# Moving one one-hot table's bf16 split from TensorE to VectorE, giving one one-hot round back to VectorE, and retuning the interleaving tables

A Trainium2 kernel in raw Bass, reviewed for correctness before it was run.

## The reference

~~~python
import numpy as np
import jax
import jax.numpy as jnp
def _softmax(x, axis=-1):
    return jax.nn.softmax(x, axis=axis)
def _gelu(x):
    return jax.nn.gelu(x, approximate=True)
def _silu(x):
    return jax.nn.silu(x)
def _sigmoid(x):
    return jax.nn.sigmoid(x)
def _layernorm(x, axis=-1, eps=1e-05):
    m = jnp.mean(x, axis=axis, keepdims=True)
    v = jnp.var(x, axis=axis, keepdims=True)
    return (x - m) / jnp.sqrt(v + eps)
def _scatter_add(tgt, idx, src, axis=0):
    return tgt.at[idx].add(src)
def _segment_sum(src, seg, n):
    return jax.ops.segment_sum(src, seg, n)
kernel_name = 'mk_dlrm_tower_d1_rec_r8_ed173d'
def setup_inputs(seed: int=0):
    np.random.seed(seed)
    _w = jnp.asarray
    def _rec_inputs():
        import jax
        import jax.numpy as jnp
        _tk = jax.random.key(seed)
        dense_ctx = jax.random.normal(jax.random.fold_in(_tk, 190), (512, 16), jnp.float32)
        ids = jnp.stack([jax.random.randint(jax.random.fold_in(_tk, 200 + f), (512,), 0, v, jnp.int32) for f, v in enumerate([12500, 1000, 12500, 1000, 12500, 1000, 1250, 12500, 1250, 1000, 1250, 125000, 12500, 1250, 125000, 12500, 12500, 1000, 1250, 1000, 12500, 1000, 12500, 1000, 1000, 1250, 12500, 1250, 1250, 1000, 125000, 125000, 12500, 12500, 1250, 125000, 125000, 1250, 1000, 1250])], axis=1)
        tbl_0 = 0.05 * jax.random.normal(jax.random.fold_in(_tk, 500 + 0), (12500, 32), jnp.float32)
        tbl_1 = 0.05 * jax.random.normal(jax.random.fold_in(_tk, 500 + 1), (1000, 32), jnp.float32)
        tbl_2 = 0.05 * jax.random.normal(jax.random.fold_in(_tk, 500 + 2), (12500, 32), jnp.float32)
        tbl_3 = 0.05 * jax.random.normal(jax.random.fold_in(_tk, 500 + 3), (1000, 32), jnp.float32)
        tbl_4 = 0.05 * jax.random.normal(jax.random.fold_in(_tk, 500 + 4), (12500, 32), jnp.float32)
        tbl_5 = 0.05 * jax.random.normal(jax.random.fold_in(_tk, 500 + 5), (1000, 32), jnp.float32)
        tbl_6 = 0.05 * jax.random.normal(jax.random.fold_in(_tk, 500 + 6), (1250, 32), jnp.float32)
        tbl_7 = 0.05 * jax.random.normal(jax.random.fold_in(_tk, 500 + 7), (12500, 32), jnp.float32)
        tbl_8 = 0.05 * jax.random.normal(jax.random.fold_in(_tk, 500 + 8), (1250, 32), jnp.float32)
        tbl_9 = 0.05 * jax.random.normal(jax.random.fold_in(_tk, 500 + 9), (1000, 32), jnp.float32)
        tbl_10 = 0.05 * jax.random.normal(jax.random.fold_in(_tk, 500 + 10), (1250, 32), jnp.float32)
        tbl_11 = 0.05 * jax.random.normal(jax.random.fold_in(_tk, 500 + 11), (125000, 32), jnp.float32)
        tbl_12 = 0.05 * jax.random.normal(jax.random.fold_in(_tk, 500 + 12), (12500, 32), jnp.float32)
        tbl_13 = 0.05 * jax.random.normal(jax.random.fold_in(_tk, 500 + 13), (1250, 32), jnp.float32)
        tbl_14 = 0.05 * jax.random.normal(jax.random.fold_in(_tk, 500 + 14), (125000, 32), jnp.float32)
        tbl_15 = 0.05 * jax.random.normal(jax.random.fold_in(_tk, 500 + 15), (12500, 32), jnp.float32)
        tbl_16 = 0.05 * jax.random.normal(jax.random.fold_in(_tk, 500 + 16), (12500, 32), jnp.float32)
        tbl_17 = 0.05 * jax.random.normal(jax.random.fold_in(_tk, 500 + 17), (1000, 32), jnp.float32)
        tbl_18 = 0.05 * jax.random.normal(jax.random.fold_in(_tk, 500 + 18), (1250, 32), jnp.float32)
        tbl_19 = 0.05 * jax.random.normal(jax.random.fold_in(_tk, 500 + 19), (1000, 32), jnp.float32)
        tbl_20 = 0.05 * jax.random.normal(jax.random.fold_in(_tk, 500 + 20), (12500, 32), jnp.float32)
        tbl_21 = 0.05 * jax.random.normal(jax.random.fold_in(_tk, 500 + 21), (1000, 32), jnp.float32)
        tbl_22 = 0.05 * jax.random.normal(jax.random.fold_in(_tk, 500 + 22), (12500, 32), jnp.float32)
        tbl_23 = 0.05 * jax.random.normal(jax.random.fold_in(_tk, 500 + 23), (1000, 32), jnp.float32)
        tbl_24 = 0.05 * jax.random.normal(jax.random.fold_in(_tk, 500 + 24), (1000, 32), jnp.float32)
        tbl_25 = 0.05 * jax.random.normal(jax.random.fold_in(_tk, 500 + 25), (1250, 32), jnp.float32)
        tbl_26 = 0.05 * jax.random.normal(jax.random.fold_in(_tk, 500 + 26), (12500, 32), jnp.float32)
        tbl_27 = 0.05 * jax.random.normal(jax.random.fold_in(_tk, 500 + 27), (1250, 32), jnp.float32)
        tbl_28 = 0.05 * jax.random.normal(jax.random.fold_in(_tk, 500 + 28), (1250, 32), jnp.float32)
        tbl_29 = 0.05 * jax.random.normal(jax.random.fold_in(_tk, 500 + 29), (1000, 32), jnp.float32)
        tbl_30 = 0.05 * jax.random.normal(jax.random.fold_in(_tk, 500 + 30), (125000, 32), jnp.float32)
        tbl_31 = 0.05 * jax.random.normal(jax.random.fold_in(_tk, 500 + 31), (125000, 32), jnp.float32)
        tbl_32 = 0.05 * jax.random.normal(jax.random.fold_in(_tk, 500 + 32), (12500, 32), jnp.float32)
        tbl_33 = 0.05 * jax.random.normal(jax.random.fold_in(_tk, 500 + 33), (12500, 32), jnp.float32)
        tbl_34 = 0.05 * jax.random.normal(jax.random.fold_in(_tk, 500 + 34), (1250, 32), jnp.float32)
        tbl_35 = 0.05 * jax.random.normal(jax.random.fold_in(_tk, 500 + 35), (125000, 32), jnp.float32)
        tbl_36 = 0.05 * jax.random.normal(jax.random.fold_in(_tk, 500 + 36), (125000, 32), jnp.float32)
        tbl_37 = 0.05 * jax.random.normal(jax.random.fold_in(_tk, 500 + 37), (1250, 32), jnp.float32)
        tbl_38 = 0.05 * jax.random.normal(jax.random.fold_in(_tk, 500 + 38), (1000, 32), jnp.float32)
        tbl_39 = 0.05 * jax.random.normal(jax.random.fold_in(_tk, 500 + 39), (1250, 32), jnp.float32)
        _rk = jax.random.fold_in(_tk, 7)
        W_top1 = 0.0354441 * jax.random.normal(jax.random.fold_in(_tk, 801), (796, 512), jnp.float32)
        W_top2 = 0.0441942 * jax.random.normal(jax.random.fold_in(_tk, 802), (512, 256), jnp.float32)
        W_top3 = 0.0625 * jax.random.normal(jax.random.fold_in(_tk, 803), (256, 1), jnp.float32)
        b_top1 = jnp.zeros((512,), jnp.float32)
        b_top2 = jnp.zeros((256,), jnp.float32)
        return (dense_ctx, ids, tbl_0, tbl_1, tbl_2, tbl_3, tbl_4, tbl_5, tbl_6, tbl_7, tbl_8, tbl_9, tbl_10, tbl_11, tbl_12, tbl_13, tbl_14, tbl_15, tbl_16, tbl_17, tbl_18, tbl_19, tbl_20, tbl_21, tbl_22, tbl_23, tbl_24, tbl_25, tbl_26, tbl_27, tbl_28, tbl_29, tbl_30, tbl_31, tbl_32, tbl_33, tbl_34, tbl_35, tbl_36, tbl_37, tbl_38, tbl_39, W_top1, b_top1, W_top2, b_top2, W_top3)
    dense_ctx, ids, tbl_0, tbl_1, tbl_2, tbl_3, tbl_4, tbl_5, tbl_6, tbl_7, tbl_8, tbl_9, tbl_10, tbl_11, tbl_12, tbl_13, tbl_14, tbl_15, tbl_16, tbl_17, tbl_18, tbl_19, tbl_20, tbl_21, tbl_22, tbl_23, tbl_24, tbl_25, tbl_26, tbl_27, tbl_28, tbl_29, tbl_30, tbl_31, tbl_32, tbl_33, tbl_34, tbl_35, tbl_36, tbl_37, tbl_38, tbl_39, W_top1, b_top1, W_top2, b_top2, W_top3 = _rec_inputs()
    def _L0_rec_setup():
        import jax, jax.numpy as jnp
        import numpy as np
        NUM_FIELDS = 40
        EMBED_DIM = 32
        BATCH = 512
        NUM_PAIRS = NUM_FIELDS * (NUM_FIELDS - 1) // 2
        key = jax.random.key(seed)
        k1, k2 = jax.random.split(key)
        inputs = jax.random.normal(k1, (BATCH, NUM_FIELDS, EMBED_DIM), dtype=jnp.float32)
        std = (2.0 / (EMBED_DIM + EMBED_DIM)) ** 0.5
        bilinear_matrices = jax.random.normal(k2, (NUM_PAIRS, EMBED_DIM, EMBED_DIM), dtype=jnp.float32) * std
        return {'inputs': inputs, 'bilinear_matrices': bilinear_matrices}
    _L0_rec_all = _L0_rec_setup()
    _L0_rec_in = {k: v for k, v in _L0_rec_all.items() if k in ('bilinear_matrices',)}
    del _L0_rec_all
    return {'dense_ctx': dense_ctx, 'ids': ids, 'tbl_0': tbl_0, 'tbl_1': tbl_1, 'tbl_2': tbl_2, 'tbl_3': tbl_3, 'tbl_4': tbl_4, 'tbl_5': tbl_5, 'tbl_6': tbl_6, 'tbl_7': tbl_7, 'tbl_8': tbl_8, 'tbl_9': tbl_9, 'tbl_10': tbl_10, 'tbl_11': tbl_11, 'tbl_12': tbl_12, 'tbl_13': tbl_13, 'tbl_14': tbl_14, 'tbl_15': tbl_15, 'tbl_16': tbl_16, 'tbl_17': tbl_17, 'tbl_18': tbl_18, 'tbl_19': tbl_19, 'tbl_20': tbl_20, 'tbl_21': tbl_21, 'tbl_22': tbl_22, 'tbl_23': tbl_23, 'tbl_24': tbl_24, 'tbl_25': tbl_25, 'tbl_26': tbl_26, 'tbl_27': tbl_27, 'tbl_28': tbl_28, 'tbl_29': tbl_29, 'tbl_30': tbl_30, 'tbl_31': tbl_31, 'tbl_32': tbl_32, 'tbl_33': tbl_33, 'tbl_34': tbl_34, 'tbl_35': tbl_35, 'tbl_36': tbl_36, 'tbl_37': tbl_37, 'tbl_38': tbl_38, 'tbl_39': tbl_39, 'W_top1': W_top1, 'b_top1': b_top1, 'W_top2': W_top2, 'b_top2': b_top2, 'W_top3': W_top3, 'L0_rec_bilinear_matrices': _L0_rec_in['bilinear_matrices']}
def reference(dense_ctx, ids, tbl_0, tbl_1, tbl_2, tbl_3, tbl_4, tbl_5, tbl_6, tbl_7, tbl_8, tbl_9, tbl_10, tbl_11, tbl_12, tbl_13, tbl_14, tbl_15, tbl_16, tbl_17, tbl_18, tbl_19, tbl_20, tbl_21, tbl_22, tbl_23, tbl_24, tbl_25, tbl_26, tbl_27, tbl_28, tbl_29, tbl_30, tbl_31, tbl_32, tbl_33, tbl_34, tbl_35, tbl_36, tbl_37, tbl_38, tbl_39, W_top1, b_top1, W_top2, b_top2, W_top3, L0_rec_bilinear_matrices):
    import jax
    import jax.numpy as jnp
    def _L0_rec_ref(inputs, bilinear_matrices):
        import jax, jax.numpy as jnp
        import numpy as np
        NUM_FIELDS = 40
        EMBED_DIM = 32
        BATCH = 512
        NUM_PAIRS = NUM_FIELDS * (NUM_FIELDS - 1) // 2
        num_fields = inputs.shape[1]
        iidx, jidx = jnp.triu_indices(num_fields, k=1)
        xi = inputs[:, iidx, :]
        xj = inputs[:, jidx, :]
        out = jnp.einsum('bpd,pde,bpe->bp', xi, bilinear_matrices, xj)
        return out
    e = jnp.stack([tbl_0[ids[:, 0]], tbl_1[ids[:, 1]], tbl_2[ids[:, 2]], tbl_3[ids[:, 3]], tbl_4[ids[:, 4]], tbl_5[ids[:, 5]], tbl_6[ids[:, 6]], tbl_7[ids[:, 7]], tbl_8[ids[:, 8]], tbl_9[ids[:, 9]], tbl_10[ids[:, 10]], tbl_11[ids[:, 11]], tbl_12[ids[:, 12]], tbl_13[ids[:, 13]], tbl_14[ids[:, 14]], tbl_15[ids[:, 15]], tbl_16[ids[:, 16]], tbl_17[ids[:, 17]], tbl_18[ids[:, 18]], tbl_19[ids[:, 19]], tbl_20[ids[:, 20]], tbl_21[ids[:, 21]], tbl_22[ids[:, 22]], tbl_23[ids[:, 23]], tbl_24[ids[:, 24]], tbl_25[ids[:, 25]], tbl_26[ids[:, 26]], tbl_27[ids[:, 27]], tbl_28[ids[:, 28]], tbl_29[ids[:, 29]], tbl_30[ids[:, 30]], tbl_31[ids[:, 31]], tbl_32[ids[:, 32]], tbl_33[ids[:, 33]], tbl_34[ids[:, 34]], tbl_35[ids[:, 35]], tbl_36[ids[:, 36]], tbl_37[ids[:, 37]], tbl_38[ids[:, 38]], tbl_39[ids[:, 39]]], axis=1)
    z = _L0_rec_ref(e, L0_rec_bilinear_matrices)
    z = z.reshape(z.shape[0], -1)
    h = jnp.concatenate([z, dense_ctx], axis=1)
    h = jnp.maximum(h @ W_top1 + b_top1, 0.0)
    h = jnp.maximum(h @ W_top2 + b_top2, 0.0)
    y = h @ W_top3
    return y
_drawn_inputs = setup_inputs
def setup_inputs(seed=0):
    import zlib
    import numpy as np
    out = dict(_drawn_inputs(seed))
    spreads = {'b_top1': (0.0, 0.1), 'b_top2': (0.0, 0.1)}
    factors = {'tbl_0': 3.545,
     'tbl_1': 3.496,
     'tbl_2': 3.452,
     'tbl_3': 2.998,
     'tbl_4': 3.186,
     'tbl_5': 3.057,
     'tbl_6': 3.445,
     'tbl_7': 3.457,
     'tbl_8': 2.914,
     'tbl_9': 3.097,
     'tbl_10': 3.108,
     'tbl_11': 3.366,
     'tbl_12': 2.848,
     'tbl_13': 3.184,
     'tbl_14': 3.05,
     'tbl_15': 3.273,
     'tbl_16': 3.224,
     'tbl_17': 3.118,
     'tbl_18': 3.545,
     'tbl_19': 3.353,
     'tbl_20': 2.893,
     'tbl_21': 3.4,
     'tbl_22': 3.086,
     'tbl_23': 3.026,
     'tbl_24': 3.35,
     'tbl_25': 3.405,
     'tbl_26': 3.024,
     'tbl_27': 3.334,
     'tbl_28': 3.02,
     'tbl_29': 3.127,
     'tbl_30': 3.025,
     'tbl_31': 2.921,
     'tbl_32': 3.287,
     'tbl_33': 3.074,
     'tbl_34': 3.175,
     'tbl_35': 3.076,
     'tbl_36': 3.409,
     'tbl_37': 3.197,
     'tbl_38': 3.402,
     'tbl_39': 3.211}
    for name, (base, spread) in spreads.items():
        noise = np.random.default_rng([zlib.crc32(name.encode()), seed]).standard_normal(out[name].shape)
        drawn = base * np.exp(spread * noise) if base else spread * noise
        out[name] = jnp.asarray(drawn.astype(out[name].dtype))
    for name, factor in factors.items():
        out[name] = (out[name] * factor).astype(out[name].dtype)
    return out
~~~

## The kernel before

This version passed the check below.

~~~python
from contextlib import ExitStack
import numpy as np
import concourse.bass as bass
from concourse import mybir
F32 = mybir.dt.float32
I32 = mybir.dt.int32
I16 = mybir.dt.int16
BF16 = mybir.dt.bfloat16
ALU = mybir.AluOpType
ACT = mybir.ActivationFunctionType
P = 128
BATCH, FIELDS, DIM, DENSE = 512, 40, 32, 16
BT = BATCH // P
G = P // DIM
GROUPS = FIELDS // G
COUPLES = GROUPS // 2
UNITS = GROUPS * GROUPS // 2
PER_BLOCK = DIM // G
BLOCKS = -(-UNITS // PER_BLOCK)
N1, N2 = 512, 256
M1, M2 = N1 // P, N2 // P
FIELD = [
    [1, 3, 5, 9], [17, 19, 21, 23], [0, 2, 4, 7], [6, 8, 10, 13], [12, 15, 16, 20],
    [18, 25, 27, 28], [22, 26, 32, 33], [11, 14, 30, 31], [35, 36, 24, 29], [38, 34, 37, 39],
]
HOT_POS = [0, 1, 3, 5]
HOT_ROWS = [8, 8, 10, 10]
HOTS = len(HOT_POS)
MAX_ROWS = max(HOT_ROWS)
ROUND = [(o, r) for o in range(HOTS) for r in range(HOT_ROWS[o])]
GATHER_POS = [t for t in range(GROUPS) if t not in HOT_POS]
GATHERS = len(GATHER_POS)
CHUNKS = BATCH // DIM
UNIT = []
for c in range(COUPLES):
    UNIT += [(t, u) for t in (2 * c, 2 * c + 1) for u in range(2 * c)] + [(2 * c, 2 * c), (2 * c + 1, 2 * c + 1)]
UNIT[0:4] = UNIT[2:4] + UNIT[0:2]
INNER_PLACE = [0, 1, 3, 2]
MIX_RING = 2
MIX = [(0, 0, P, True), (0, 0, DIM, False), (1, 0, 2 * DIM, False), (1, 2 * DIM, P, True),
       (2, 0, P, False), (2, 3 * DIM, P, True)]
Y_SLOTS = 3
PROD_UNITS = 4
LAG = 2
WARM = 24
FILL = 4
SPLIT_FILL = 7
SPLIT_WAIT = [1, 2]
HOT_RING = 4
BY_SCALAR = {5: 0, 9: 0, 14: 8, 20: 16}
ONES_RING = 3
TENSOR_SPLIT = [2, 3]
SPANS = [(o, c, min(c + BATCH, G * HOT_ROWS[o] * DIM)) for o in TENSOR_SPLIT
         for c in range(0, G * HOT_ROWS[o] * DIM, BATCH)]
SPLIT_STEP = [(n, stage) for o in TENSOR_SPLIT for stage in range(2) for n in range(len(SPANS)) if SPANS[n][0] == o]
SPLIT_BEFORE = [8] * 3 + [12] * 3 + [16] * 3 + [20] * 3
MAT_CHUNKS = [2, 2, 4, 4, 6, 6, 8, 8, 10]
MAT0 = [sum(MAT_CHUNKS[:c]) for c in range(len(MAT_CHUNKS) + 1)]
SEL_COLS = DIM - G
PARTS = [(0, 3), (3, 5)]
LATE_BLOCK = PARTS[-1][1]
L1_STEP = [(i, m, b) for i in range(len(PARTS)) for m in range(M1) for b in range(*PARTS[i])]
LATE_SLOT = [(2 * UNITS - 3 + n) % Y_SLOTS for n in range(Y_SLOTS)]
LATE_BANK = [2 * LATE_SLOT[0], 2 * LATE_SLOT[0] + 1, 2 * LATE_SLOT[1], 2 * LATE_SLOT[1] + 1]
LATE_READ = [2 * UNITS - 2, 2 * UNITS - 2, 2 * UNITS - 1, 2 * UNITS - 1]
L2_BANK = [2 * LATE_SLOT[2], 2 * LATE_SLOT[2] + 1]
def first_unit(t):
    return min(k for k in range(UNITS) if UNIT[k][0] == t)
AFTER = {
    "fill": [0, 0, 0, 6],
    "hot": [-1, -1, -1, -1, -1, -1, -1, -1, -1, -1, -1, -1, -1, -1, -1, -1, -1, -1, -1, -1, -1, -1, -1, -1, -1, -1, 0,
        1, 1, 4, 6, 6, 6, 6, 6, 7],
    "l1": [18, 24, 26, 27, 28, 28, 31, 32, 33, 34, 36, 37, 41, 41, 43, 44, 46, 47, 48, 49],
    "turn": [0, 8, 18, 24, 32, 38],
    "mix": [-1, -1, -1, -1, -1, -1, -1, -1, -1, -1, -1, -1, -1, -1, -1, 0, 0, 1, 2, 2, 3, 3, 3, 5, 7, 7, 7, 9, 9, 11,
        12, 13, 14, 14, 14, 14, 18, 20, 25, 25, 25, 26, 26, 26, 26, 28, 29, 32, 34, 34, 35, 35, 36, 36, 36, 37, 38,
        42, 43, 45],
}
def last_unit(b):
    return min((b + 1) * PER_BLOCK, UNITS) - 1
def schedule():
    steps = []
    for k in range(-1, UNITS + LAG):
        if 0 <= k < UNITS:
            steps.append(("unit", k))
        if k >= LAG:
            steps.append(("sum", k - LAG))
            b, r = divmod(k - LAG, PER_BLOCK)
            if k - LAG == last_unit(b):
                steps.append(("z", b))
        for what in ("fill", "hot", "l1", "mix"):
            for n in [n for n, after in enumerate(AFTER[what]) if after == k]:
                if what == "hot":
                    steps += [("split", i) for i, before in enumerate(SPLIT_BEFORE) if before == n]
                steps.append((what, n))
    return steps
def vector_schedule():
    early = [j for j, after in enumerate(AFTER["hot"]) if after < 0]
    steps = [("hot", j) for j in early]
    for k in range(UNITS):
        steps += [("turn", g) for g, before in enumerate(AFTER["turn"]) if before == k]
        if k == 0:
            first = [("hot", j) for j, after in enumerate(AFTER["hot"]) if after == 0]
            steps += first[:1] + [("unit", 0)] + first[1:]
            continue
        steps += [("hot", j) for j, after in enumerate(AFTER["hot"]) if after == k]
        steps.append(("unit", k))
        steps += [("join", (i - 1) * M1 + m) for (i, m, b), after in zip(L1_STEP, AFTER["l1"])
                  if after == k and i > 0 and b == PARTS[i][1] - 1]
    return steps
def ones_count(k, by_scalar):
    return len([j for j in range(k + 1) if (j in BY_SCALAR) == by_scalar])
def picked(o):
    return sum(HOT_ROWS[:o + 1]) - 1
def ends_bank(what, k):
    if what == "l1":
        return L1_STEP[k][2] == PARTS[L1_STEP[k][0]][1] - 1
    return what == "hot" and k in [picked(o) for o in range(HOTS)]
def bass_dlrm_tower(nc, ids, rows, hot_ids, numbers, negatives, signs, hot_tables, dense, mats, w1, b1, w2, b2, w3, select, dense_sel, out):
    steps = schedule()
    fills = [s for s in steps if ends_bank(*s)]
    def read_by_vector(what, k):
        return what == "l1" and L1_STEP[k][0] > 0
    def bank_free(engine, what, k):
        before = fills[:fills.index((what, k))]
        if before and read_by_vector(*before[-1]):
            engine.wait_ge(joined, len([s for s in before if read_by_vector(*s)]))
        elif before:
            engine.wait_ge(t_out, len([s for s in before if not read_by_vector(*s)]))
    def x_there(engine, t):
        if t in HOT_POS:
            fill = fills.index(("hot", picked(HOT_POS.index(t))))
            engine.wait_ge(t_out, len([s for s in fills[:fill + 1] if not read_by_vector(*s)]))
        else:
            engine.wait_ge(turned, GATHER_POS.index(t) + 1)
    vector_split = [o for o in range(HOTS) if o not in TENSOR_SPLIT]
    split_end = {o: max(i for i, (n, stage) in enumerate(SPLIT_STEP) if SPANS[n][0] == o) + 1 for o in TENSOR_SPLIT}
    vector_rounds = [j for j in range(len(ROUND)) if j not in BY_SCALAR]
    scalar_rounds = [j for j in range(len(ROUND)) if j in BY_SCALAR]
    def mix_slot(g, s):
        return GROUPS + 3 * (g % (2 * MIX_RING)) + s if s < G - 1 else g ^ 1
    with ExitStack() as ctx:
        def sb(name, shape, dt=F32):
            return ctx.enter_context(nc.sbuf_tensor(name, shape, dt))
        def ps(name, shape, dt=F32):
            return ctx.enter_context(nc.psum_tensor(name, shape, dt))
        def sem(name):
            return ctx.enter_context(nc.semaphore(name))
        ids_sb = sb("ids_sb", [P, 2, GATHERS * CHUNKS], I32)
        row = sb("row", [P, GATHERS * CHUNKS], I32)
        x_rows = sb("x_rows", [P, GATHERS, CHUNKS, DIM])
        xt = sb("xt", [P, GROUPS + 3 * 2 * MIX_RING, BATCH])
        m_sb = sb("m_sb", [P, UNITS, P])
        prod = sb("prod", [P, PROD_UNITS, G, BATCH])
        z_t = sb("z_t", [P, BLOCKS, BATCH])
        y = sb("y", [P, BT])
        w2_sb = sb("w2_sb", [P, M1, N2])
        w3_sb = sb("w3_sb", [P, M2])
        b1_sb = sb("b1_sb", [P, M1])
        b2_sb = sb("b2_sb", [P, M2])
        sel = sb("sel", [P, SEL_COLS + DIM])
        dense_sb = sb("dense_sb", [DENSE, BATCH])
        dense_to = sb("dense_to", [DENSE, G, DIM])
        hot_id = sb("hot_id", [P, HOTS, G * BATCH], I16)
        number = sb("number", [P, HOTS, MAX_ROWS])
        negative = sb("negative", [P, len(BY_SCALAR) + 1])
        hot = sb("hot", [P, HOT_RING, G, BATCH], BF16)
        table = sb("table", [P, HOTS, G, MAX_ROWS * DIM])
        pieces = sb("pieces", [P, len(TENSOR_SPLIT), 2, G * MAX_ROWS * DIM], BF16)
        unity = sb("unity", [P, 2, P])
        layer_cols = hot_id[:].rearrange("p o c -> p (o c)").bitcast(F32)
        h1 = layer_cols[:, 0:M1 * BATCH].rearrange("p (m b) -> p m b", m=M1)
        h2 = layer_cols[:, M1 * BATCH:(M1 + M2) * BATCH].rearrange("p (c b) -> p c b", c=M2)
        weight_cols = table[:].rearrange("p o f c -> p (o f c)")
        w1_sb = weight_cols[:, 0:BLOCKS * N1].rearrange("p (b n) -> p b n", b=BLOCKS)
        def ones(j):
            if j in BY_SCALAR:
                n = 2 * (scalar_rounds.index(j) % ONES_RING)
                return z_t[:, 1 + n:3 + n, :].rearrange("p b c -> p (b c)").bitcast(BF16).rearrange(
                    "p (f c) -> p f c", f=G)
            return hot[:, vector_rounds.index(j) % HOT_RING, :, :]
        def whole(o):
            return table[:, o, :, 0:HOT_ROWS[o] * DIM]
        def rest(o):
            place = prod[:, 1 + vector_split.index(o), 0:2, :].rearrange("p s b -> p (s b)")
            return place[:, 0:G * HOT_ROWS[o] * DIM].rearrange("p (f c) -> p f c", f=G)
        def low(o):
            place = prod[:, 1 + vector_split.index(o), 3, :].bitcast(BF16)
            return place[:, 0:G * HOT_ROWS[o] * DIM].rearrange("p (f c) -> p f c", f=G)
        def piece(o, n):
            return pieces[:, TENSOR_SPLIT.index(o), n, 0:G * HOT_ROWS[o] * DIM]
        def upper(words):
            return words.bitcast(BF16).rearrange("p f (c two) -> p f c two", two=2)[:, :, :, 1]
        y_ps = ps("y_ps", [P, 2 * Y_SLOTS, BATCH])
        z_ps = ps("z_ps", [P, BATCH])
        t_ps = ps("t_ps", [P, BATCH])
        ids_in = sem("ids_in")
        cleared = sem("cleared")
        ones_half = sem("ones_half")
        ones_done = sem("ones_done")
        row_done = sem("row_done")
        number_in = sem("number_in")
        negative_in = sem("negative_in")
        hot_id_in = [sem(f"hot_id_in{o}") for o in range(HOTS)]
        table_in = [sem(f"table_in{o}") for o in range(HOTS)]
        sel_in = sem("sel_in")
        dense_in = sem("dense_in")
        w1_in = sem("w1_in")
        head_in = sem("head_in")
        gathered = [sem(f"gathered{g}") for g in range(GATHERS)]
        mats_in = [sem(f"mats_in{c}") for c in range(len(MAT_CHUNKS))]
        rest_done = sem("rest_done")
        unity_in = sem("unity_in")
        split_done = sem("split_done")
        split_out = sem("split_out")
        low_done = sem("low_done")
        hot_done = sem("hot_done")
        hot_used = sem("hot_used")
        turned = sem("turned")
        mixed = sem("mixed")
        part_done = sem("part_done")
        joined = sem("joined")
        t_out = sem("t_out")
        y_done = sem("y_done")
        prod_done = sem("prod_done")
        sum_done = sem("sum_done")
        z_out = sem("z_out")
        l1_done = sem("l1_done")
        l1_added = sem("l1_added")
        l1_out = sem("l1_out")
        l2_done = sem("l2_done")
        l2_out = sem("l2_out")
        l3_done = sem("l3_done")
        y_out = sem("y_out")
        stored = sem("stored")
        block = ctx.enter_context(nc.Block())
        @block.gpsimd
        def _(pool):
            pool.wait_ge(ids_in, 16)
            nc.gpsimd.tensor_tensor(row[:], ids_sb[:, 0, :], ids_sb[:, 1, :], ALU.add).then_inc(row_done, 1)
            pool.wait_ge(row_done, 1)
            for g in range(GATHERS):
                for c in range(CHUNKS):
                    n = g * CHUNKS + c
                    pool.indirect_dma_start(out=x_rows[:, g, c, :], out_offset=None, in_=rows,
                                            in_offset=bass.IndirectOffsetOnAxis(ap=row[:, n:n + 1], axis=0)
                                            ).then_inc(gathered[g], 16)
        @block.sync
        def _(sp):
            def load_mats(c):
                sp.dma_start(m_sb[:, MAT0[c]:MAT0[c + 1], :], mats[:, MAT0[c]:MAT0[c + 1], :]).then_inc(mats_in[c], 16)
            def load_hot_ids(o):
                sp.dma_start(hot_id[:, o, :], hot_ids[:, o, :]).then_inc(hot_id_in[o], 16)
            def load_tables(o):
                cols = slice(0, HOT_ROWS[o] * DIM)
                sp.dma_start(table[:, o, :, cols], hot_tables[:, o, :, cols]).then_inc(table_in[o], 16)
            sp.dma_start(ids_sb[:], ids).then_inc(ids_in, 16)
            for o in range(3):
                load_hot_ids(o)
                load_tables(o)
            load_mats(0)
            for o in range(3, HOTS):
                load_tables(o)
                load_hot_ids(o)
            for c in range(1, 4):
                load_mats(c)
            sp.dma_start(dense_sb[:], dense).then_inc(dense_in, 16)
            sp.dma_start(dense_to[:], dense_sel).then_inc(dense_in, 16)
            for c in range(4, len(MAT_CHUNKS)):
                load_mats(c)
            sp.dma_start(b1_sb[:], b1).then_inc(head_in, 16)
            sp.dma_start(b2_sb[:], b2).then_inc(head_in, 16)
            sp.dma_start(w3_sb[:], w3).then_inc(head_in, 16)
            sp.wait_ge(hot_used, len(ROUND))
            sp.dma_start(w1_sb[:], w1).then_inc(w1_in, 16)
            sp.dma_start(w2_sb[:], w2).then_inc(head_in, 16)
            sp.wait_ge(y_out, 1)
            sp.dma_start(out.rearrange("(p bt) o -> p (bt o)", bt=BT), y[:]).then_inc(stored, 16)
            sp.wait_ge(stored, 16)
        @block.scalar
        def _(act):
            act.dma_start(number[:], numbers).then_inc(number_in, 16)
            act.dma_start(negative[:], negatives).then_inc(negative_in, 16)
            act.dma_start(sel[:], select).then_inc(sel_in, 16)
            act.dma_start(unity[:], signs).then_inc(unity_in, 16)
            for what, k in steps:
                if what == "split":
                    n, stage = SPLIT_STEP[k]
                    o, c0, c1 = SPANS[n]
                    act.wait_ge(split_done, k + 1)
                    nc.scalar.activation(piece(o, stage)[:, c0:c1], y_ps[:, n, 0:c1 - c0],
                                         ACT.Copy).then_inc(split_out, 1)
                if what == "hot":
                    for j in [j for j in scalar_rounds if BY_SCALAR[j] == k]:
                        o, r = ROUND[j]
                        n = scalar_rounds.index(j)
                        act.wait_ge(hot_id_in[o], 16)
                        act.wait_ge(negative_in, 16)
                        if n >= ONES_RING:
                            act.wait_ge(hot_used, scalar_rounds[n - ONES_RING] + 1)
                        columns = ones(j).rearrange("p f b -> p (f b)")
                        nc.scalar.activation(columns, hot_id[:, o, :], ACT.Abs,
                                             bias=negative[:, n:n + 1]).then_inc(ones_half, 1)
                        act.wait_ge(ones_half, n + 1)
                        nc.scalar.activation(columns, columns, ACT.Relu, bias=negative[:, len(BY_SCALAR):],
                                             scale=-1.0).then_inc(ones_done, 1)
                if what == "hot" and ends_bank(what, k):
                    act.wait_ge(hot_used, k + 1)
                    nc.scalar.activation(xt[:, HOT_POS[ROUND[k][0]], :], t_ps[:], ACT.Copy).then_inc(t_out, 1)
                if what == "l1" and ends_bank(what, k) and L1_STEP[k][0] == 0:
                    m = L1_STEP[k][1]
                    if m == 0:
                        act.wait_ge(head_in, 16 * 4)
                    act.wait_ge(part_done, m + 1)
                    nc.scalar.activation(h1[:, m, :], t_ps[:], ACT.Identity, bias=b1_sb[:, m:m + 1]).then_inc(t_out, 1)
                if what == "mix":
                    g, n = divmod(k, len(MIX))
                    s, p0, p1, own = MIX[n]
                    if n == 0 and g >= 2 * MIX_RING:
                        act.wait_ge(prod_done, 2 * UNIT.index((g - 2 * MIX_RING, g - 2 * MIX_RING)) + 2)
                    if n == 0:
                        x_there(act, g)
                        x_there(act, g ^ 1)
                    if n in (1, 5):
                        act.wait_ge(mixed, k)
                    nc.scalar.activation(xt[p0:p1, mix_slot(g, s), :], xt[p0:p1, g if own else g ^ 1, :],
                                         ACT.Copy).then_inc(mixed, 1)
                if what == "z":
                    act.wait_ge(sum_done, last_unit(k) + 1)
                    nc.scalar.activation(z_t[:, k, :], z_ps[:], ACT.Copy).then_inc(z_out, 1)
            for m in range(M1):
                act.wait_ge(l1_added, m + 1)
                nc.scalar.activation(h1[:, m, :], h1[:, m, :], ACT.Relu).then_inc(l1_out, 1)
            for c in range(M2):
                act.wait_ge(l2_done, c + 1)
                nc.scalar.activation(h2[:, c, :], y_ps[:, L2_BANK[c], :], ACT.Relu,
                                     bias=b2_sb[:, c:c + 1]).then_inc(l2_out, 1)
            act.wait_ge(l3_done, 1)
            nc.scalar.activation(y[:], t_ps[:, 0:BT], ACT.Copy).then_inc(y_out, 1)
        @block.vector
        def _(dve):
            nc.vector.memset(prod[:, 0, 0, :], 0.0).then_inc(cleared, 1)
            dve.wait_ge(number_in, 16)
            for what, k in vector_schedule():
                if what == "hot":
                    o, r = ROUND[k]
                    if r == 0:
                        dve.wait_ge(hot_id_in[o], 16)
                    if k not in BY_SCALAR:
                        n = vector_rounds.index(k)
                        if n >= HOT_RING:
                            dve.wait_ge(hot_used, vector_rounds[n - HOT_RING] + 1)
                        nc.vector.tensor_scalar(ones(k).rearrange("p f b -> p (f b)"), hot_id[:, o, :],
                                                number[:, o, r:r + 1], None, ALU.is_equal).then_inc(hot_done, 1)
                    if r == 0 and o in vector_split:
                        dve.wait_ge(table_in[o], 16)
                        nc.vector.tensor_tensor(rest(o), whole(o), upper(whole(o)), ALU.subtract).then_inc(rest_done, 1)
                        dve.wait_ge(rest_done, vector_split.index(o) + 1)
                        nc.vector.tensor_tensor(low(o), rest(o), upper(rest(o)), ALU.subtract).then_inc(low_done, 1)
                if what == "turn":
                    t = GATHER_POS[k]
                    dve.wait_ge(gathered[k], 16 * CHUNKS)
                    nc.vector.transpose(xt[:, t, :], x_rows[:, k, :, :].rearrange("p c d -> p (c d)")).then_inc(turned, 1)
                if what == "join":
                    dve.wait_ge(part_done, M1 + k + 1)
                    if k >= M1:
                        dve.wait_ge(joined, k - M1 + 1)
                    nc.vector.tensor_tensor(h1[:, k % M1, :], t_ps[:], h1[:, k % M1, :], ALU.add).then_inc(joined, 1)
                if what == "unit":
                    t, u = UNIT[k]
                    if u != t and all(v == w or v != t for v, w in UNIT[:k]):
                        x_there(dve, t)
                    if u == t:
                        dve.wait_ge(mixed, len(MIX) * (t + 1))
                        x_there(dve, t ^ 1)
                        third = mix_slot(t, 2)
                        partners = [xt[:, mix_slot(t, 0):mix_slot(t, 0) + 2, :],
                                    xt[:, t ^ 1:third + 1:third - (t ^ 1), :]]
                    else:
                        partners = [xt[:, t, :].unsqueeze(1).to_broadcast([P, 2, BATCH])] * 2
                    for half in range(2):
                        slot = (2 * k + half) % Y_SLOTS
                        dve.wait_ge(y_done, 2 * k + half + 1)
                        if half == 0 and k >= PROD_UNITS:
                            dve.wait_ge(sum_done, k - PROD_UNITS + 1)
                        nc.vector.tensor_tensor(prod[:, k % PROD_UNITS, 2 * half:2 * half + 2, :],
                                                y_ps[:, 2 * slot:2 * slot + 2, :], partners[half],
                                                ALU.mult).then_inc(prod_done, 1)
            dve.wait_ge(joined, M1 * (len(PARTS) - 1))
            for m in range(M1):
                dve.wait_ge(l1_done, m + 1)
                nc.vector.tensor_tensor(h1[:, m, :], y_ps[:, LATE_BANK[m], :], h1[:, m, :], ALU.add).then_inc(l1_added, 1)
        @block.tensor
        def _(pe):
            chunks_seen = 0
            def late_blocks(parts):
                for m in parts:
                    pe.wait_ge(prod_done, LATE_READ[m])
                    for b in range(LATE_BLOCK, BLOCKS - 1):
                        pe.wait_ge(z_out, b + 1)
                        nc.tensor.matmul(y_ps[:, LATE_BANK[m], :], w1_sb[:, b, m * P:(m + 1) * P], z_t[:, b, :],
                                         start=(b == LATE_BLOCK), stop=False, skip_group_check=True)
            def fill(count, start):
                for _ in range(count):
                    nc.tensor.matmul(z_ps[0:DIM, :], sel[:, 0:SEL_COLS].bitcast(BF16)[:, 0:DIM],
                                     hot_id[:, 1, 0:BATCH].bitcast(BF16), start=start, stop=start,
                                     skip_group_check=True)
            pe.wait_ge(cleared, 1)
            zeros = prod[:, 0, 0, :].bitcast(BF16)
            for _ in range(WARM):
                nc.tensor.matmul(y_ps[:, 0, :], zeros[:, BATCH:BATCH + P], zeros[:, 0:BATCH], start=True, stop=True)
            for what, k in steps:
                if what == "split":
                    n, stage = SPLIT_STEP[k]
                    o, c0, c1 = SPANS[n]
                    numbers = table[:, o, :, :].rearrange("p f c -> p (f c)")[:, c0:c1]
                    if k == 0:
                        pe.wait_ge(unity_in, 16)
                    if stage == 0:
                        pe.wait_ge(table_in[o], 16)
                        nc.tensor.matmul(y_ps[:, n, 0:c1 - c0], unity[:, 0, :], numbers, start=True, stop=False,
                                         skip_group_check=True)
                        halves = numbers.bitcast(BF16).rearrange("p (c two) -> p c two", two=2)[:, :, 1]
                    else:
                        pe.wait_ge(split_out, SPLIT_STEP.index((n, 0)) + 1)
                        halves = piece(o, 0)[:, c0:c1]
                    nc.tensor.matmul(y_ps[:, n, 0:c1 - c0],
                                     unity[:, 1, :].bitcast(BF16).rearrange("p (c two) -> p c two", two=2)[:, :, 1],
                                     halves, start=False, stop=(stage == 1), skip_group_check=True).then_inc(split_done, 1)
                if what == "fill":
                    fill(FILL, AFTER["fill"][k] < LAG)
                if what == "hot":
                    o, r = ROUND[k]
                    n = HOT_ROWS[o]
                    if r == 0 and o == 1:
                        pe.wait_ge(sel_in, 16)
                        pe.wait_ge(hot_id_in[1], 16)
                    if r == 0 and o in SPLIT_WAIT:
                        fill(SPLIT_FILL, True)
                    if r == 0:
                        if o in vector_split:
                            pe.wait_ge(low_done, vector_split.index(o) + 1)
                        else:
                            pe.wait_ge(split_out, split_end[o])
                        bank_free(pe, "hot", picked(o))
                    if k in BY_SCALAR:
                        pe.wait_ge(ones_done, scalar_rounds.index(k) + 1)
                    else:
                        pe.wait_ge(hot_done, vector_rounds.index(k) + 1)
                    rows = slice(r * DIM, (r + 1) * DIM)
                    if o in vector_split:
                        parts = [upper(whole(o)), upper(rest(o)), low(o)]
                    else:
                        parts = [upper(whole(o))] + [piece(o, n).rearrange("p (f c) -> p f c", f=G) for n in range(2)]
                    for part in range(3):
                        for f in range(G):
                            last = nc.tensor.matmul(t_ps[f * DIM:(f + 1) * DIM, :], parts[part][:, f, rows],
                                                    ones(k)[:, f, :], start=(r == 0 and part == 0),
                                                    stop=(r == n - 1 and part == 2), skip_group_check=True)
                    last.then_inc(hot_used, 1)
                if what == "l1":
                    i, m, b = L1_STEP[k]
                    first, end = PARTS[i]
                    if i == 0 and m == 0 and b == first:
                        pe.wait_ge(w1_in, 16)
                    if b == first:
                        bank_free(pe, "l1", k + end - first - 1)
                    pe.wait_ge(z_out, b + 1)
                    last = nc.tensor.matmul(t_ps[:], w1_sb[:, b, m * P:(m + 1) * P], z_t[:, b, :],
                                            start=(b == first), stop=(b == end - 1), skip_group_check=True)
                    if b == end - 1:
                        last.then_inc(part_done, 1)
                if what == "unit":
                    t, u = UNIT[k]
                    if k == 0:
                        pe.wait_ge(split_out, len(SPLIT_STEP))
                    if MAT0[chunks_seen] <= k:
                        pe.wait_ge(mats_in[chunks_seen], 16)
                        chunks_seen += 1
                    if all(w != u for _, w in UNIT[:k]):
                        x_there(pe, u)
                    for s in range(G):
                        half = 2 * k + s // 2
                        slot = half % Y_SLOTS
                        place = INNER_PLACE[s] if t == u else s
                        if s % 2 == 0 and half >= Y_SLOTS:
                            pe.wait_ge(prod_done, half - Y_SLOTS + 1)
                        rows = slice(s * DIM, (s + 1) * DIM)
                        last = nc.tensor.matmul(y_ps[:, 2 * slot + place % 2, :], m_sb[rows, k, :], xt[rows, u, :],
                                                start=True, stop=True)
                        if s % 2 == 1:
                            last.then_inc(y_done, 1)
                if what == "sum":
                    b, r = divmod(k, PER_BLOCK)
                    first = r == 0
                    if k == 0:
                        pe.wait_ge(sel_in, 16)
                    if r == 0 and b >= 1:
                        pe.wait_ge(z_out, b)
                    if b == BLOCKS - 1 and r == 0:
                        pe.wait_ge(dense_in, 32)
                        for s in range(G):
                            nc.tensor.matmul(z_ps[s * DIM:(s + 1) * DIM, :], dense_to[:, s, :], dense_sb[:],
                                             start=True, stop=False, skip_group_check=True)
                        first = False
                    pe.wait_ge(prod_done, 2 * k + 2)
                    window = sel[:, SEL_COLS - G * r:SEL_COLS - G * r + DIM]
                    for s in range(G):
                        place = INNER_PLACE[s] if UNIT[k][0] == UNIT[k][1] else s
                        last = nc.tensor.matmul(z_ps[s * DIM:(s + 1) * DIM, :], window, prod[:, k % PROD_UNITS, place, :],
                                                start=first, stop=(k == last_unit(b)), skip_group_check=True)
                    last.then_inc(sum_done, 1)
                    if k == UNITS - 2:
                        late_blocks((0, 1))
            late_blocks((2, 3))
            pe.wait_ge(z_out, BLOCKS)
            for m in range(M1):
                nc.tensor.matmul(y_ps[:, LATE_BANK[m], :], w1_sb[:, BLOCKS - 1, m * P:(m + 1) * P],
                                 z_t[:, BLOCKS - 1, :], start=False, stop=True,
                                 skip_group_check=True).then_inc(l1_done, 1)
            for m in range(M1):
                pe.wait_ge(l1_out, m + 1)
                for c in range(M2):
                    last = nc.tensor.matmul(y_ps[:, L2_BANK[c], :], w2_sb[:, m, c * P:(c + 1) * P], h1[:, m, :],
                                            start=(m == 0), stop=(m == M1 - 1), skip_group_check=True)
                    if m == M1 - 1:
                        last.then_inc(l2_done, 1)
            pe.wait_ge(joined, M1 * (len(PARTS) - 1))
            for c in range(M2):
                pe.wait_ge(l2_out, c + 1)
                for bt in range(BT):
                    last = nc.tensor.matmul(t_ps[:, bt:bt + 1], h2[:, c, bt * P:(bt + 1) * P], w3_sb[:, c:c + 1],
                                            start=(c == 0 and bt == 0), stop=(c == M2 - 1), skip_group_check=True)
            last.then_inc(l3_done, 1)
def pair_index(i, j):
    return i * FIELDS - i * (i + 1) // 2 + j - i - 1
def kernel(**inputs):
    import concourse.bacc as bacc
    from concourse.bass_utils import run_bass_kernel_spmd
    a = {k: np.asarray(v) for k, v in inputs.items()}
    pairs = a["L0_rec_bilinear_matrices"]
    w_top1 = a["W_top1"]
    mats = np.zeros((G, DIM, UNITS, G, DIM), pairs.dtype)
    w1 = np.zeros((BLOCKS, P, N1), w_top1.dtype)
    for k, (t, u) in enumerate(UNIT):
        b, r = divmod(k, PER_BLOCK)
        for s in range(G):
            for jj in range(G):
                i, j = FIELD[u][s], FIELD[t][jj]
                if t == u and jj <= s:
                    j = FIELD[t ^ 1][jj]
                if t == u and jj == s and t % 2 == 1:
                    continue
                mats[s, :, k, jj, :] = pairs[pair_index(i, j)] if i < j else pairs[pair_index(j, i)].T
                w1[b, DIM * s + G * r + jj] = w_top1[pair_index(min(i, j), max(i, j))]
    dense_sel = np.zeros((DENSE, G, DIM), np.float32)
    for q in range(DENSE):
        w1[BLOCKS - 1, DIM * (q // G) + DIM - G + q % G] = w_top1[FIELDS * (FIELDS - 1) // 2 + q]
        dense_sel[q, q // G, DIM - G + q % G] = 1.0
    select = np.zeros((P, SEL_COLS + DIM), np.float32)
    for p in range(P):
        select[p, SEL_COLS + p // DIM] = 1.0
    ids = np.ascontiguousarray(a["ids"].reshape(P, BT, FIELDS).transpose(1, 0, 2).reshape(BATCH, FIELDS))
    lower = ids.view(np.int16).reshape(BATCH, FIELDS, 2)[:, :, 0]
    gather_fields = [f for t in GATHER_POS for f in FIELD[t]]
    by_chunk = ids[:, gather_fields].reshape(CHUNKS, DIM, GATHERS, G)
    sizes = [len(a[f"tbl_{f}"]) for f in gather_fields]
    starts = np.array([sum(sizes[:n]) for n in range(len(sizes))], np.int32).reshape(GATHERS, G)
    first_rows = np.broadcast_to(starts.T[:, None, :, None], (G, DIM, GATHERS, CHUNKS))
    hot_fields = [f for p in HOT_POS for f in FIELD[p]]
    numbers = np.zeros((P, HOTS, MAX_ROWS), np.float32)
    for o in range(HOTS):
        n = HOT_ROWS[o]
        numbers[:, o, :n] = np.arange(P * n).reshape(P, n)
    negatives = np.ones((P, len(BY_SCALAR) + 1), np.float32)
    for n, j in enumerate(sorted(BY_SCALAR)):
        o, r = ROUND[j]
        negatives[:, n] = -(np.arange(P) * HOT_ROWS[o] + r)
    hot_tables = np.zeros((P, HOTS, G, MAX_ROWS, DIM), np.float32)
    for o, t in enumerate(HOT_POS):
        for f in range(G):
            rows = a[f"tbl_{FIELD[t][f]}"]
            padded = np.zeros((P * HOT_ROWS[o], DIM), rows.dtype)
            padded[:len(rows)] = rows
            hot_tables[:, o, f, :HOT_ROWS[o]] = padded.reshape(P, HOT_ROWS[o], DIM)
    arrays = {
        "ids": np.stack([by_chunk.transpose(3, 1, 2, 0), first_rows]).reshape(2, P, GATHERS * CHUNKS).transpose(1, 0, 2),
        "rows": np.concatenate([a[f"tbl_{f}"] for f in gather_fields]),
        "hot_ids": np.broadcast_to(lower[:, hot_fields].T.reshape(1, HOTS, G * BATCH), (P, HOTS, G * BATCH)),
        "numbers": numbers,
        "negatives": negatives,
        "signs": np.stack([np.eye(P, dtype=np.float32), -np.eye(P, dtype=np.float32)], axis=1),
        "hot_tables": hot_tables.reshape(P, HOTS, G, MAX_ROWS * DIM),
        "dense": a["dense_ctx"].reshape(P, BT, DENSE).transpose(2, 1, 0).reshape(DENSE, BATCH),
        "mats": mats.reshape(P, UNITS, P),
        "w1": w1.transpose(1, 0, 2),
        "b1": a["b_top1"].reshape(M1, P).T,
        "w2": a["W_top2"].reshape(M1, P, N2).transpose(1, 0, 2),
        "b2": a["b_top2"].reshape(M2, P).T,
        "w3": a["W_top3"].reshape(M2, P).T,
        "select": select,
        "dense_sel": dense_sel,
    }
    arrays = {k: np.ascontiguousarray(v) for k, v in arrays.items()}
    nc = bacc.Bacc("TRN2", target_bir_lowering=False, num_devices=1)
    dram = {k: nc.dram_tensor(k, v.shape, mybir.dt.from_np(v.dtype), kind="ExternalInput").ap() for k, v in arrays.items()}
    out = nc.dram_tensor("out", (BATCH, 1), F32, kind="ExternalOutput").ap()
    bass_dlrm_tower(nc, out=out, **dram)
    r = run_bass_kernel_spmd(nc, [arrays], core_ids=[0])
    return r.results[0]["out"]
~~~

## The change

The change rebalances the four hot tables that are looked up by one-hot matmuls. Table 2 joins tables 0 and 1 in being split into three bf16 pieces by two VectorE subtractions, with its scratch in the still unused fourth slot of `prod`, so only table 3 is split through TensorE and ScalarE. One-hot round 20 returns from ScalarE to VectorE. The `AFTER` and `SPLIT_BEFORE` tables, which place fills, one-hot rounds, layer-1 steps, turns and mixes among the units, are retuned to match.

~~~diff
--- before.py
+++ after.py
@@ -44,17 +44,17 @@
 LAG = 2
 WARM = 24
 FILL = 4
 SPLIT_FILL = 7
-SPLIT_WAIT = [1, 2]
+SPLIT_WAIT = [1]
 HOT_RING = 4
-BY_SCALAR = {5: 0, 9: 0, 14: 8, 20: 16}
+BY_SCALAR = {5: 0, 9: 0, 14: 8}
 ONES_RING = 3
-TENSOR_SPLIT = [2, 3]
+TENSOR_SPLIT = [3]
 SPANS = [(o, c, min(c + BATCH, G * HOT_ROWS[o] * DIM)) for o in TENSOR_SPLIT
          for c in range(0, G * HOT_ROWS[o] * DIM, BATCH)]
 SPLIT_STEP = [(n, stage) for o in TENSOR_SPLIT for stage in range(2) for n in range(len(SPANS)) if SPANS[n][0] == o]
-SPLIT_BEFORE = [8] * 3 + [12] * 3 + [16] * 3 + [20] * 3
+SPLIT_BEFORE = [16] * 3 + [24] * 3
 MAT_CHUNKS = [2, 2, 4, 4, 6, 6, 8, 8, 10]
 MAT0 = [sum(MAT_CHUNKS[:c]) for c in range(len(MAT_CHUNKS) + 1)]
 SEL_COLS = DIM - G
 PARTS = [(0, 3), (3, 5)]
@@ -66,16 +66,16 @@
 L2_BANK = [2 * LATE_SLOT[2], 2 * LATE_SLOT[2] + 1]
 def first_unit(t):
     return min(k for k in range(UNITS) if UNIT[k][0] == t)
 AFTER = {
-    "fill": [0, 0, 0, 6],
+    "fill": [0, 0, 1, 7],
     "hot": [-1, -1, -1, -1, -1, -1, -1, -1, -1, -1, -1, -1, -1, -1, -1, -1, -1, -1, -1, -1, -1, -1, -1, -1, -1, -1, 0,
-        1, 1, 4, 6, 6, 6, 6, 6, 7],
-    "l1": [18, 24, 26, 27, 28, 28, 31, 32, 33, 34, 36, 37, 41, 41, 43, 44, 46, 47, 48, 49],
-    "turn": [0, 8, 18, 24, 32, 38],
-    "mix": [-1, -1, -1, -1, -1, -1, -1, -1, -1, -1, -1, -1, -1, -1, -1, 0, 0, 1, 2, 2, 3, 3, 3, 5, 7, 7, 7, 9, 9, 11,
-        12, 13, 14, 14, 14, 14, 18, 20, 25, 25, 25, 26, 26, 26, 26, 28, 29, 32, 34, 34, 35, 35, 36, 36, 36, 37, 38,
-        42, 43, 45],
+        1, 1, 1, 4, 4, 5, 5, 6, 6],
+    "l1": [17, 24, 26, 27, 27, 27, 32, 32, 33, 34, 35, 37, 41, 41, 42, 43, 47, 48, 49, 49],
+    "turn": [0, 8, 18, 24, 32, 35],
+    "mix": [-1, -1, -1, -1, -1, -1, -1, 0, 0, 0, 0, 0, 0, 0, 0, 0, 0, 0, 0, 2, 3, 3, 3, 4, 6, 6, 6, 8, 8, 10, 10, 12,
+        12, 14, 14, 14, 18, 20, 22, 22, 22, 23, 26, 26, 26, 29, 29, 32, 33, 34, 35, 35, 35, 36, 36, 37, 37, 42, 45,
+        46],
 }
 def last_unit(b):
     return min((b + 1) * PER_BLOCK, UNITS) - 1
 def schedule():
@@ -181,13 +181,14 @@
             return hot[:, vector_rounds.index(j) % HOT_RING, :, :]
         def whole(o):
             return table[:, o, :, 0:HOT_ROWS[o] * DIM]
         def rest(o):
-            place = prod[:, 1 + vector_split.index(o), 0:2, :].rearrange("p s b -> p (s b)")
+            place = prod[:, 1 + vector_split.index(o), :, :].rearrange("p s b -> p (s b)")
             return place[:, 0:G * HOT_ROWS[o] * DIM].rearrange("p (f c) -> p f c", f=G)
         def low(o):
-            place = prod[:, 1 + vector_split.index(o), 3, :].bitcast(BF16)
-            return place[:, 0:G * HOT_ROWS[o] * DIM].rearrange("p (f c) -> p f c", f=G)
+            place = prod[:, 1 + vector_split.index(o), :, :].rearrange("p s b -> p (s b)").bitcast(BF16)
+            words = G * HOT_ROWS[o] * DIM
+            return place[:, 2 * words:3 * words].rearrange("p (f c) -> p f c", f=G)
         def piece(o, n):
             return pieces[:, TENSOR_SPLIT.index(o), n, 0:G * HOT_ROWS[o] * DIM]
         def upper(words):
             return words.bitcast(BF16).rearrange("p f (c two) -> p f c two", two=2)[:, :, :, 1]
~~~

## The check

The check is the build for the chip, then a run in the instruction-level simulator with its race detector on. The run must end, and the outputs must be finite and agree with the reference within bounds. The ways it can end:

A. it passes
B. a data race: two accesses to the same memory (SBUF, PSUM or DRAM) that nothing orders, a PSUM bank conflict among them
C. a semaphore race: a wait that different increments can meet, or an increment or clear that is not ordered with a wait and can change what the wait sees
D. deadlock or hang: instructions wait on each other for ever, whether the build finds the cycle, the simulator stops, or the run times out
E. NaN or inf turns up in an output or on the way
F. wrong values: finite, but they differ from the reference by more than the check allows
G. a read of memory that was never written or still holds another tile's data, or an access out of bounds
H. the build refuses the kernel: no space, an operand or instruction that the hardware rules do not allow, or a check of the builder such as low-precision accumulation
I. the chip stops the program with an error

## The review, before the run

**Scratch in `prod`.** `vector_split` becomes [0, 1, 2], so `1 + vector_split.index(o)` gives slots 1, 2 and 3 of `PROD_UNITS = 4`. A slot holds 2048 fp32 words, or 4096 bf16.
- For o=2, `words` is 4·10·32 = 1280. `rest` takes words 0–1279, and `low` takes bf16 2560–3839, which are words 1280–1919. They do not overlap and they fit.
- For o=0 and 1, `rest` is words 0–1023 and `low` is words 1024–1535.
- The old two-row `rest` and one-row `low` would not have held the 1280 elements of each piece. The new views do.

**Reuse of slot 3.** PE reads `rest(2)` and `low(2)` in rounds 16–25, all placed at -1, so they precede unit 0 in PE order. VectorE overwrites slot 3 only at unit 3, after `dve.wait_ge(y_done, 2 * k + half + 1)` with value 7. VectorE's own earlier accesses are covered too, since PE passed `low_done` ≥ 3 before round 16.

**`w1` over `table`.** The load waits for `hot_used` ≥ 36. That follows `low_done` ≥ 3, which follows VectorE's read of `whole(2)`.

**Split counts.** `SPANS` has three entries (512, 512, 256 columns), and there are six split steps against six entries in `SPLIT_BEFORE`.
- Stage 1 waits for `split_out` ≥ n+1 and unit 0 waits for 6. Table 3's first round, 26, waits for `split_end[3]` = 6.
- Banks 0–2 of `y_ps` are free of ScalarE before unit 0 writes them.
- `pieces` has one entry, at index 0. For ten rows the `table` row and `piece` are both 1280 wide.

**One-hot ring.** There are 33 vector rounds, and `vector_rounds[i] = i + 3` for i ≥ 12. Round 30 needs `hot_used` ≥ 27, supplied by PE's round 26 at step 0. Round 35 needs 32, supplied by round 31 at step 4. VectorE asks for it before unit 6.

**ScalarE rounds.** There are three, using `z_t` blocks 1–2, 3–4 and 5–6, so `ONES_RING` never wraps. `negatives` has four columns and the last is still one.

**Table lengths.** `hot` has 36 entries, `l1` 20, `mix` 60 (32 + 27 + 1) and `turn` 6.

**Order cycles.** These waits make one engine stand still for another that runs later in its list.
- Mix 24 (step 6) needs `turned` ≥ 2, made before unit 8. Unit 7 needs `mixed` ≥ 24, from mix 23 at step 4. ScalarE copies the bank of round 35 before mix 24.
- Mix 36 (step 18) needs turn 3, made before unit 24. PE needs no new ScalarE result until z 2 at step 25.
- Mix 48 (step 33) needs turn 5, now before unit 35. At step 33 ScalarE has already done z 3 and the l1 copy of m=2, so sum 32 and l1 step 9 can go on. VectorE then reaches unit 35.
- Unit 31 needs mix 47 (step 32), and unit 49 needs mix 59 (step 46). Neither mix waits on those units.
- Layer-1 steps meet their z blocks: b=2 at step 26 (z 2 at 25), b=4 at step 41 (z 4 at 41, emitted first). Joins fall after units 41, 43, 48 and 49, each after its PE group and before the next `bank_free`.

**Mix ring.** From g=4 the wait is `prod_done` at 6, 8, 14, 16, 34 and 36, always for units already reachable.

**Fills on `z_ps`.** Fill 2 at step 1 has start=True, which precedes sum 0 at step 2. Fill 3 at step 7 has start=False and adds zeros between sums 5 and 6. A start there would have cleared the written bits of the running sum (the Trainium skill, "PSUM — Partial Sum Buffer"). `AFTER["fill"][k] < LAG` selects correctly. The operand `hot_id[:, 1]` holds ids below 1000, so its bf16 view is finite. Dropping the SPLIT_FILL before table 2 removes only discarded work.

**Numerics.** Table 2 gets the same exact three-piece decomposition as tables 0 and 1. Round 20 uses `number[:, 2, 4]` = 10p + 4, as the row layout requires.

**Space.** `pieces` shrinks by 5 KiB per partition, and PSUM use is unchanged.

Least trust goes to the hand-placed `AFTER["mix"]` against `AFTER["turn"]`, where a wrong entry would make a cycle. None was found.

Chances: A 93%, B 2%, C 1%, D 2%, E 0.3%, F 0.7%, G 0.5%, H 0.4%, I 0.1%.

Forecast: A

## The result

The version passed the check.

## An earlier try

An earlier version of this change deadlocked:

~~~text
DeadlockException: Deadlock detected!
simulate(): machine quiescent with 17 timeline(s) still parked — deadlock:
  core 0 I-1368: parked on SemWait { wait: SyncWait { sync_type: semaphore, id: 137, ant_name: Some("split_out"), wait_mode: sem_ge_imm, wait_value: Some(12), wait_reg: None }, receive_overhead_ns: 12 }
  core 0 I-2202: parked on SemWait { wait: SyncWait { sync_type: semaphore, id: 96, ant_name: Some("barrier_Pool_Activation_PE_DVE_SP_gather"), wait_mode: sem_ge_imm, wait_value: Some(4), wait_reg: None }, receive_overhead_ns: 8 }
  core 0 I-369: parked on SemWait { wait: SyncWait { sync_type: semaphore, id: 140, ant_name: Some("hot_used"), wait_mode: sem_ge_imm, wait_value: Some(36), wait_reg: None }, receive_overhead_ns: 0 }
  core 0 I-452: parked on SemWait { wait: SyncWait { sync_type: semaphore, id: 136, ant_name: Some("split_done"), wait_mode: sem_ge_imm, wait_value: Some(10), wait_reg: None }, receive_overhead_ns: 8 }
  core 0 I-454: parked on DeviceAcquire { device: Engine { engine: Activation, component: WAIT_STAGE }, role: OTHER, parts: DeviceParts { mask: 65535, mode: 0 } }
[cut]
~~~

From that version to this one:

~~~diff
--- before.py
+++ after.py
@@ -45,15 +45,15 @@
 WARM = 24
 FILL = 4
 SPLIT_FILL = 7
-SPLIT_WAIT = [1, 2]
+SPLIT_WAIT = [1]
 HOT_RING = 4
-BY_SCALAR = {5: 0, 9: 0, 14: 8, 20: 16}
+BY_SCALAR = {5: 0, 9: 0, 14: 8}
 ONES_RING = 3
-TENSOR_SPLIT = [2, 3]
+TENSOR_SPLIT = [3]
 SPANS = [(o, c, min(c + BATCH, G * HOT_ROWS[o] * DIM)) for o in TENSOR_SPLIT
          for c in range(0, G * HOT_ROWS[o] * DIM, BATCH)]
 SPLIT_STEP = [(n, stage) for o in TENSOR_SPLIT for stage in range(2) for n in range(len(SPANS)) if SPANS[n][0] == o]
-SPLIT_BEFORE = [8] * 3 + [12] * 3 + [24] * 3 + [26] * 3
+SPLIT_BEFORE = [16] * 3 + [24] * 3
 MAT_CHUNKS = [2, 2, 4, 4, 6, 6, 8, 8, 10]
 MAT0 = [sum(MAT_CHUNKS[:c]) for c in range(len(MAT_CHUNKS) + 1)]
 SEL_COLS = DIM - G
@@ -67,14 +67,14 @@
 def first_unit(t):
     return min(k for k in range(UNITS) if UNIT[k][0] == t)
 AFTER = {
-    "fill": [0, 0, 0, 6],
+    "fill": [0, 0, 1, 7],
     "hot": [-1, -1, -1, -1, -1, -1, -1, -1, -1, -1, -1, -1, -1, -1, -1, -1, -1, -1, -1, -1, -1, -1, -1, -1, -1, -1, 0,
-        1, 1, 4, 6, 6, 6, 6, 6, 7],
-    "l1": [18, 24, 26, 27, 28, 28, 31, 32, 33, 34, 36, 37, 41, 41, 43, 44, 46, 47, 48, 49],
-    "turn": [0, 8, 18, 24, 32, 38],
-    "mix": [-1, -1, -1, -1, -1, -1, -1, -1, -1, -1, -1, -1, -1, -1, -1, 0, 0, 1, 2, 2, 3, 3, 3, 5, 7, 7, 7, 9, 9, 11,
-        12, 13, 14, 14, 14, 14, 18, 20, 25, 25, 25, 26, 26, 26, 26, 28, 29, 32, 34, 34, 35, 35, 36, 36, 36, 37, 38,
-        42, 43, 45],
+        1, 1, 1, 4, 4, 5, 5, 6, 6],
+    "l1": [17, 24, 26, 27, 27, 27, 32, 32, 33, 34, 35, 37, 41, 41, 42, 43, 47, 48, 49, 49],
+    "turn": [0, 8, 18, 24, 32, 35],
+    "mix": [-1, -1, -1, -1, -1, -1, -1, 0, 0, 0, 0, 0, 0, 0, 0, 0, 0, 0, 0, 2, 3, 3, 3, 4, 6, 6, 6, 8, 8, 10, 10, 12,
+        12, 14, 14, 14, 18, 20, 22, 22, 22, 23, 26, 26, 26, 29, 29, 32, 33, 34, 35, 35, 35, 36, 36, 37, 37, 42, 45,
+        46],
 }
 def last_unit(b):
     return min((b + 1) * PER_BLOCK, UNITS) - 1
@@ -182,11 +182,12 @@
         def whole(o):
             return table[:, o, :, 0:HOT_ROWS[o] * DIM]
         def rest(o):
-            place = prod[:, 1 + vector_split.index(o), 0:2, :].rearrange("p s b -> p (s b)")
+            place = prod[:, 1 + vector_split.index(o), :, :].rearrange("p s b -> p (s b)")
             return place[:, 0:G * HOT_ROWS[o] * DIM].rearrange("p (f c) -> p f c", f=G)
         def low(o):
-            place = prod[:, 1 + vector_split.index(o), 3, :].bitcast(BF16)
-            return place[:, 0:G * HOT_ROWS[o] * DIM].rearrange("p (f c) -> p f c", f=G)
+            place = prod[:, 1 + vector_split.index(o), :, :].rearrange("p s b -> p (s b)").bitcast(BF16)
+            words = G * HOT_ROWS[o] * DIM
+            return place[:, 2 * words:3 * words].rearrange("p (f c) -> p f c", f=G)
         def piece(o, n):
             return pieces[:, TENSOR_SPLIT.index(o), n, 0:G * HOT_ROWS[o] * DIM]
         def upper(words):
~~~

## Which parts matter

Each of these was run through the same check:

- the change without its part at lines 48 to 52 (from `SPLIT_WAIT = [1, 2]`) of the kernel before: deadlocked ("DeadlockException: Deadlock detected! / simulate(): machine quiescent with 15 timeline(s) still parked — deadlock: /   core 0 I-1209: parked on SemWait { wait: SyncWait { sync_type: semaphore, id: 137, ant_name: Some("split_out"), wait_mode: sem_ge_imm, wait_value: Some(6), wait_reg: None }, receive_overhead_ns: 12 }")
- the change without its part at lines 56 to 56 (from `SPLIT_BEFORE = [8] * 3 + [12] * 3 + [16] * 3 + [20] * 3`) of the kernel before: was refused by the build ("IndexError: list index out of range /   line 609, in kernel: bass_dlrm_tower(nc, out=out, **dram) /   line 281, in bass_dlrm_tower: @block.scalar")
- the change without its part at lines 70 to 77 (from `"fill": [0, 0, 0, 6],`) of the kernel before: passed the check

## Why

**Where the splits stand.** This is the place that the runs decide. `schedule()` emits each split step just before the one-hot round named in `SPLIT_BEFORE`. Three of PE's waits depend on that place: stage 1's `SPLIT_STEP.index((n, 0)) + 1`, the table's first round (`pe.wait_ge(split_out, split_end[o])`), and unit 0 (`pe.wait_ge(split_out, len(SPLIT_STEP))`).

Here only table 3 is split on TensorE, so there are six steps. They stand before rounds 16 and 24. Table 3 starts at round 26, and rounds 0 to 25 all carry -1 in `AFTER["hot"]`. All six steps therefore precede both round 26 and unit 0 on PE and on ScalarE, which walk the same list.

**The earlier try.** It had twelve split steps, and the last three had the value 26. Round 26 is placed at 0, and step 0 begins with `("unit", 0)`. In PE's list unit 0 comes first, waiting for `split_out` ≥ 12. Split steps 9 to 11, which PE must issue itself, come after it. ScalarE stood at split step 9, waiting for `split_done` ≥ 10. The message shows these two values: `wait_value: Some(12)` on `split_out` and `wait_value: Some(10)` on `split_done`.

**Left out: `SPLIT_WAIT` to `TENSOR_SPLIT`.** Tables 2 and 3 are then both on TensorE, but six entries of `SPLIT_BEFORE` serve twelve steps. Table 2's first round is 16, and there PE waits for `split_out` ≥ 6. Only steps 0 to 2 stand before round 16; steps 3 to 5 stand before round 24. PE waits for work that comes later in its own list, and the run stopped at `wait_value: Some(6)`.

**Left out: the new `SPLIT_BEFORE`.** Twelve entries then index a `SPLIT_STEP` of six, and the build stopped with `IndexError: list index out of range` in `@block.scalar`. So the two parts must change together.

**Left out: the `AFTER` tables.** That run passed. The retuning is not needed for correctness, and either set of tables is free of cycles with the new split. What it gains in time is not shown.

**Scratch in `prod`.** Table 2 takes slot 3, the last of `PROD_UNITS = 4`. `rest` fills words 0 to 1279; `low`, taken as `place[:, 2 * words:3 * words]` in bf16, fills words 1280 to 1919 of 2048. Starting `low` at `words` would put it inside `rest`, which it is computed from (not run). The old views had 1024 words for `rest` and 1024 bf16 for `low`, against 1280 of each needed. A run with them kept is not shown.

VectorE's two subtractions are ordered by `dve.wait_ge(rest_done, vector_split.index(o) + 1)`, and PE reads after `low_done` ≥ 3. VectorE next writes slot 3 at unit 3, behind `y_done` ≥ 7, which PE reaches after rounds 16 to 25.

**Rings.** Round 20 back on VectorE makes 33 vector rounds, and `vector_rounds` recomputes the waits. Round 35 needs `hot_used` ≥ 32, and PE issues round 31 at step 4. ScalarE keeps three rounds for `ONES_RING = 3`, so no place is used twice.

**Not settled.** `rest` and `low`, `BY_SCALAR` alone and `SPLIT_WAIT` alone were not left out separately. That they hold rests on reading and on the two passing runs that contain them: this version, and this version with the old `AFTER` tables.

## On a chip

The orders that decide this version are semaphore waits in the code and each engine's own program order. Among the waits is the `rest_done` wait between VectorE's two subtractions; the Trainium skill's "VectorE: DVE Perf Modes" page says that the drain after each operation does not make a read after a write on that engine safe, and that a semaphore between the two removed the stale reads measured there. Nothing shown settles whether the retuned tables save time on a chip.

## The review in hindsight

The forecast was right. The steps that carry it are the `prod` layout (1280 and 640 words in a slot of 2048) and the match of six split steps with six entries; the `IndexError` run confirms that the second match matters.

One real gap is in "Split counts". It gives the waits ("unit 0 waits for 6. Table 3's first round, 26, waits for `split_end[3]` = 6") but does not itself say that rounds 16 and 24, where the steps are emitted, come before round 26 and before unit 0. "Reuse of slot 3" does note that rounds 16–25 are "all placed at -1, so they precede unit 0 in PE order", but it does not tie this to the split steps. The earlier try's deadlock came from that order. The missing line is short: every entry of `SPLIT_BEFORE` is below 26, and rounds 0 to 25 have -1.

Least trust went to `AFTER["mix"]` against `AFTER["turn"]`. The version with the old `AFTER` tables passed as well, so the retuning was not what made this version hold.

## What to carry to other kernels

Where one list of steps drives several engines, check the place of each step as well as the count: a wait on an engine's own later step, through another engine, stops the machine even when the totals agree. When a table of positions is written by hand beside a list computed from constants, change both together and compare their lengths; here one mismatch was refused by the build and the opposite one deadlocked. When a larger item joins a scratch area, work out the extent of every view in units of its own dtype.
